# A change to a kernel

A Trainium2 kernel in Tile for eight cores. Each change is traced through the code before it is run; then its result is given, and at the end why.

## The inputs

From the reference program:

~~~python
kernel_name = 'mk_seq_preln_d1_jaxref_r8_ccb9d7'
~~~

The reference program's inputs, by name, type and shape, before any split over the cores:

~~~text
L0_attn_x: bfloat16 [4, 256, 256]
L0_attn_wq: bfloat16 [2048, 256]
L0_attn_wk: bfloat16 [512, 256]
L0_attn_wv: bfloat16 [512, 256]
L0_attn_wo: bfloat16 [256, 2048]
L0_ffn_W1: bfloat16 [1024, 256]
L0_ffn_W2: bfloat16 [256, 1024]
L0_ffn_W3: bfloat16 [1024, 256]
~~~

## The kernel

This version passes the check below.

~~~python
import itertools
import numpy as np
import ml_dtypes
import concourse.bass as bass
from concourse import mybir
from concourse.libnrt import PhysicalAddress
from concourse.replica_groups import get_dma_mask_from_physical, logical_to_physical_core_id
BF = mybir.dt.bfloat16
F32 = mybir.dt.float32
AF = mybir.ActivationFunctionType
ALU = mybir.AluOpType
def input_shard_spec():
    g = ("core_b", "hbm")
    every = ("core_a", "core_b", "hbm")
    return {
        "L0_attn_x": ("core_a", None, None),
        "L0_attn_wq": (g, None),
        "L0_attn_wk": (g, None),
        "L0_attn_wv": (g, None),
        "L0_attn_wo": (None, g),
        "L0_ffn_W1": (every, None),
        "L0_ffn_W2": (every, None),
        "L0_ffn_W3": (every, None),
    }
def _hadamard(n):
    h = np.ones((1, 1), np.float32)
    while h.shape[0] < n:
        h = np.block([[h, h], [h, -h]])
    return h
def _constants():
    bf = ml_dtypes.bfloat16
    c = {}
    pos = np.arange(256, dtype=np.float64)
    inv = 1.0 / 10000.0 ** (np.arange(0, 128, 2, dtype=np.float64) / 128)
    ang = np.concatenate([inv, inv])[:, None] * pos[None, :]
    c["trig"] = np.concatenate([np.cos(ang), np.sin(ang)], axis=1)
    h8 = _hadamard(8)
    mix = np.zeros((32, 4, 2, 8, 32), np.float32)
    for g in range(2):
        for al in range(4):
            for a in range(8):
                mix[:, al, g, a, :] = h8[a, 2 * al + g] * np.eye(32) / 32.0
    fold = np.zeros((128, 144), np.float32)
    for r in range(8):
        for p in range(16):
            for twice in range(2):
                fold[16 * r + p, 64 * twice + 32 * (r // 4) + p + 16] = 1.0
    c["late"] = np.concatenate([mix.reshape(128, 512), _hadamard(128), fold, fold / 4.0], axis=1)
    diff = pos[None, :] - pos[:128, None]
    masks = np.zeros((8, 128, 1024), np.float64)
    for core in range(8):
        for h in range(4):
            lam = 2.0 ** (-8.0 * (4 * (core % 4) + h + 1) / 16)
            masks[core, :, 256 * h:256 * h + 256] = np.where(diff >= 0, np.exp(-lam * np.maximum(diff, 0)), 0.0)
    c["mask"] = masks
    return {k: np.ascontiguousarray(v).astype(bf) for k, v in c.items()}
def kernel(tc, ins, outs):
    nc = tc.nc
    consts = {k: nc.inline_tensor(v, name="kc_" + k) for k, v in _constants().items()}
    pid = nc.sync.partition_id()
    groups = [list(range(8))]
    x_in = ins["L0_attn_x"]
    out_rows = outs[0].rearrange("b s d -> (b s) d")
    with (
        tc.sbuf_pool(name="sb", bufs=1) as sb,
        tc.psum_pool(name="ps", bufs=1) as ps,
    ):
        def S(shape, dt, name):
            return sb.tile(shape, dt, name=name)
        ring = itertools.cycle(range(6))
        def P(shape, dt, name, bank=None):
            bank = next(ring) if bank is None else bank
            return ps.tile(shape, dt, name=name, tag=f"bank{bank}", bufs=1)
        x_sb = [S([128, 2, 256], BF, f"x_sb{b}") for b in range(2)]
        xp = [S([128, 2, 256], BF, f"xp{b}") for b in range(2)]
        part = [S([128, 2, 256], BF, f"part{b}") for b in range(2)]
        parts = [S([128, 2, 256], BF, f"parts{b}") for b in range(2)]
        fino = [S([128, 128], BF, f"fino{b}") for b in range(2)]
        fin = [[S([128, 2, 256], BF, f"fin{b}{pair}") for pair in range(2)] for b in range(2)]
        ident_t = S([128, 128], BF, "ident")
        ident = ident_t[:]
        trig_t = S([128, 2, 256], BF, "trig")
        trig = trig_t[:]
        late = S([128, 928], BF, "late")
        mix = late[:, 0:512].rearrange("p (g c) -> p g c", g=2)
        had = late[:, 512:640]
        fold = late[:, 640:784]
        fold4 = late[:, 784:928]
        core_t = S([128, 1024], BF, "core_t")
        mask = core_t[:].rearrange("p (h c) -> p h c", h=4)
        wq = S([128, 4, 256], BF, "wq")
        wk = S([128, 256], BF, "wk")
        wv = S([128, 256], BF, "wv")
        wo = S([128, 2, 512], BF, "wo")
        w1 = S([128, 256], BF, "w1")
        w3 = S([128, 256], BF, "w3")
        w2 = S([128, 2, 128], BF, "w2")
        agi = S([128, 512], BF, "agi")
        ag = S([128, 8, 512], BF, "ag")
        ag2 = S([128, 8, 256], BF, "ag2")
        hid = [S([128, 8, 64], BF, f"hid{b}") for b in range(2)]
        xc2 = [S([128, 256], BF, f"xc2{b}") for b in range(2)]
        dg = [S([128, 64], BF, f"dg{b}") for b in range(2)]
        agi2 = S([128, 256], BF, "agi2")
        half = S([128, 4], F32, "half")
        warm = S([128, 128], BF, "warm")
        wqT = S([128, 2, 4, 128], BF, "wqT")
        wkT = S([128, 2, 128], BF, "wkT")
        wvT = S([128, 2, 128], BF, "wvT")
        woT = S([128, 4, 256], BF, "woT")
        xnT = S([128, 2, 512], BF, "xnT")
        ET = mybir.EngineType
        with (
            tc.collective(
                replica_groups=groups, shared_outs=[t[:] for t in (ag, ag2, *xp, *parts, *fin[0], *fin[1])], sems=9
            ) as cc,
            tc.manual_schedule(engines={ET.PE, ET.Activation, ET.DVE, ET.Pool, ET.SP}),
        ):
            sems = iter(cc.sems)
            def send(dst, src, **kw):
                sem = next(sems)
                inc = cc.remote_dma_broadcast_einops(dst, src, remote_sem=sem, **kw)
                cc.wait_inc(sem, inc, acquire=[dst])
            pending = {}
            def send_piece(key, dsts, piece, src, last, **kw):
                if key not in pending:
                    pending[key] = [next(sems), 0]
                pending[key][1] += cc.remote_dma_broadcast_einops(piece, src, remote_sem=pending[key][0], **kw)
                if last:
                    cc.wait_inc(*pending[key], acquire=[d[:] for d in dsts])
            nc.vector.memset(warm[:], 0.0)
            for b in range(2):
                nc.vector.memset(xc2[b][64:128], 0.0)
                nc.vector.memset(dg[b][64:128], 0.0)
            nc.vector.memset(wk[:, 0:1], 0.0)
            nc.vector.memset(half[:], -0.5)
            nc.sync.dma_start(out=x_sb[0][:], in_=x_in[0].rearrange("(h p) d -> p h d", p=128))
            nc.scalar.dma_start(out=wk[:], in_=ins["L0_attn_wk"][:, :])
            nc.scalar.preload_act_table_set("silu_and_others")
            wq_in = ins["L0_attn_wq"].rearrange("(h e) d -> e h d", e=128)
            for hp in range(2):
                nc.sync.dma_start(out=wq[:, 2 * hp:2 * hp + 2], in_=wq_in[:, 2 * hp:2 * hp + 2])
            nc.sync.dma_start(out=x_sb[1][:], in_=x_in[1].rearrange("(h p) d -> p h d", p=128))
            nc.sync.dma_start(out=wv[:], in_=ins["L0_attn_wv"][:, :])
            for c in range(2):
                nc.sync.dma_start(out=trig_t[:, c], in_=consts["trig"][:, 256 * c:256 * c + 256])
            my_mask = consts["mask"][bass.ds(pid, 1)].rearrange("o p c -> (o p) c")
            for c in (slice(0, 512), slice(512, 1024)):
                nc.sync.dma_start(out=core_t[:, c], in_=my_mask[:, c])
            nc.gpsimd.memset(ident, 1.0)
            nc.gpsimd.affine_select(
                out=ident, in_=ident, pattern=[[-1, 128]], compare_op=ALU.is_equal, fill=0.0, base=0,
                channel_multiplier=1,
            )
            nc.gpsimd.dma_start(out=w1[:], in_=ins["L0_ffn_W1"][:, :])
            nc.gpsimd.dma_start(out=w3[:], in_=ins["L0_ffn_W3"][:, :])
            nc.gpsimd.dma_start(
                out=w2[:], in_=ins["L0_ffn_W2"].rearrange("d (a g p) -> (d a) g p", g=2, p=128)
            )
            nc.gpsimd.dma_start(out=late[:], in_=consts["late"][:, :])
            def clear(b, pair):
                nc.gpsimd.memset(fin[b][pair][:], 0.0)
            clear(0, 0)
            clear(0, 1)
            for k in range(2):
                nc.sync.dma_start(out=wo[:, k], in_=ins["L0_attn_wo"][128 * k:128 * k + 128, :])
            spin_t = P([128, 512], F32, "spin", bank=6)
            def spin(n, cols=128):
                for _ in range(n):
                    nc.tensor.matmul(spin_t[:, 0:cols], warm[:], warm[:, 0:cols], start=True, stop=True)
            mv_t = S([128, 4, 2], F32, "mv")
            ve_t, rs_t, rsq_t = [S([128, 4], F32, n) for n in ("ve", "rs", "rsq")]
            ln = []
            for b in range(2):
                two = slice(2 * b, 2 * b + 2)
                ln.append(dict(
                    st=S([128, 2, 6], F32, f"st{b}"), mv=mv_t[:, two], rs=rs_t[:, two], rs2=rsq_t[:, two],
                    xn=S([128, 2, 256], BF, f"xn{b}"), nm=S([128, 1], F32, f"nm{b}"),
                ))
            def ln1_stats(b, hs=(0, 1)):
                t = ln[b]
                for h in hs:
                    nc.vector.bn_stats(out=t["st"][:, h, :], in_=x_sb[b][:, h, :])
            def ln1_aggr(b, h):
                t = ln[b]
                nc.vector.bn_aggr(out=t["mv"][:, h, :], in_=t["st"][:, h, :])
            def ln1_mean(b):
                junk = S([128, 256], BF, f"junk{b}")
                nc.scalar.activation(
                    junk[:], x_sb[b][:, 1, :], AF.Identity, scale=-1.0 / 256, accum_out=ln[b]["nm"][:]
                )
            def ln1_scales():
                nc.gpsimd.tensor_scalar(out=ve_t[:], in0=mv_t[:, :, 1], scalar1=1e-5, scalar2=None, op0=ALU.add)
                nc.gpsimd.tensor_tensor(out=rs_t[:], in0=ve_t[:], in1=half[:], op=ALU.pow)
                nc.gpsimd.tensor_tensor(out=rsq_t[:], in0=rs_t[:], in1=rs_t[:], op=ALU.mult)
            def ln1_center(b):
                t = ln[b]
                nc.vector.tensor_scalar(
                    out=t["xn"][:, 0, :], in0=x_sb[b][:, 0, :], scalar1=t["mv"][:, 0, 0:1], scalar2=None,
                    op0=ALU.subtract,
                )
                mean, op = (t["nm"][:], ALU.add) if b == 0 else (t["mv"][:, 1, 0:1], ALU.subtract)
                nc.vector.tensor_scalar(
                    out=t["xn"][:, 1, :], in0=x_sb[b][:, 1, :], scalar1=mean, scalar2=None, op0=op
                )
            def x_transpose(b, pX):
                for h in range(2):
                    for dh in range(2):
                        nc.tensor.transpose(
                            pX[dh][:, 128 * h:128 * h + 128], ln[b]["xn"][:, h, 128 * dh:128 * dh + 128], ident
                        )
            kr = [S([128, 2, 256], BF, f"kr{b}") for b in range(2)]
            qr = [S([128, 2, 4, 256], BF, f"qr{b}") for b in range(2)]
            kk = [S([128, 2, 256], BF, f"kk{b}") for b in range(2)]
            qq = [S([128, 4, 256], BF, f"qq{b}") for b in range(2)]
            v = [S([128, 2, 128], BF, f"v{b}") for b in range(2)]
            def proj_k(b):
                pk = P([128, 256], F32, f"pk{b}")
                for dh in range(2):
                    nc.tensor.matmul(
                        pk[:], wkT[:, dh], xnT[:, dh, 256 * b:256 * b + 256], start=dh == 0, stop=dh == 1
                    )
                nc.scalar.copy(kk[b][:, 0], pk[:])
                nc.scalar.copy(kk[b][0:64, 1], pk[64:128])
                nc.scalar.mul(kk[b][64:128, 1], pk[0:64], -1.0)
            def proj_q(b, hp):
                proj_q_out(b, hp, proj_q_mm(b, hp))
            def proj_q_mm(b, hp):
                pq = P([128, 2, 256], F32, f"pq{b}{hp}")
                for u in range(2):
                    for dh in range(2):
                        nc.tensor.matmul(
                            pq[:, u], wqT[:, dh, 2 * hp + u], xnT[:, dh, 256 * b:256 * b + 256],
                            start=dh == 0, stop=dh == 1,
                        )
                return pq
            def proj_q_out(b, hp, pq):
                nc.scalar.copy(qq[b][:, 2 * hp:2 * hp + 2], pq[:])
            def proj_v(b):
                pv = P([128, 2, 128], F32, f"pv{b}")
                for jt in range(2):
                    for dh in range(2):
                        c = 256 * b + 128 * jt
                        nc.tensor.matmul(
                            pv[:, jt], xnT[:, dh, c:c + 128], wvT[:, dh], start=dh == 0, stop=dh == 1
                        )
                return pv
            def proj_v_out(b, pv):
                for jt in range(2):
                    nc.scalar.mul(v[b][:, jt], pv[:, jt], ln[b]["rs2"][:, jt:jt + 1])
            kcs = [[S([128, 2, 256], BF, f"k{n}{b}") for n in "cs"] for b in range(2)]
            def rope_k(b):
                kc, ks = kcs[b]
                for m in range(2):
                    for n in range(2):
                        nc.vector.tensor_tensor(out=kcs[b][n][:, m], in0=kk[b][:, m], in1=trig[:, n], op=ALU.mult)
                nc.vector.tensor_tensor(out=kr[b][:, 0], in0=kc[:, 0], in1=ks[:, 1], op=ALU.subtract)
                nc.vector.tensor_tensor(out=kr[b][:, 1], in0=kc[:, 1], in1=ks[:, 0], op=ALU.add)
            def rope_q(b, hp, n, eng):
                u = slice(2 * hp, 2 * hp + 2)
                eng.tensor_tensor(
                    out=qr[b][:, n, u], in0=qq[b][:, u], in1=trig[:, n:n + 1, :].to_broadcast([128, 2, 256]),
                    op=ALU.mult,
                )
            p0 = [S([128, 4, 256], BF, f"p0{b}") for b in range(2)]
            p1 = [S([128, 4, 128], BF, f"p1{b}") for b in range(2)]
            oT = [S([128, 4, 256], BF, f"oT{b}") for b in range(2)]
            s0 = {}
            def scores_mm(b, hp, bank=None, ns=(0, 1)):
                u = slice(2 * hp, 2 * hp + 2)
                if 0 in ns:
                    s0[b, hp] = P([128, 2, 256], F32, f"s0{b}{hp}", bank=bank)
                for n in ns:
                    nc.tensor.matmul(s0[b, hp][:], kr[b][:, n, 0:128], qr[b][:, n, u], start=n == 0, stop=n == 1)
            def scores_mask(b, hp):
                u = slice(2 * hp, 2 * hp + 2)
                nc.vector.tensor_tensor(out=p0[b][:, u], in0=s0[b, hp][:], in1=mask[:, u], op=ALU.mult)
            def scores_late(b):
                s1 = P([128, 4, 128], F32, f"s1{b}")
                for n in range(2):
                    nc.tensor.matmul(
                        s1[:], kr[b][:, n, 128:256], qr[b][:, n, :, 128:256], start=n == 0, stop=n == 1
                    )
                if b == 0:
                    s1c = S([128, 4, 128], BF, f"s1c{b}")
                    nc.scalar.copy(s1c[:], s1[:])
                    return lambda: nc.gpsimd.tensor_tensor(out=p1[b][:], in0=s1c[:], in1=mask[:, :, 0:128], op=ALU.mult)
                else:
                    for u in (slice(0, 2), slice(2, 4)):
                        nc.vector.tensor_tensor(out=p1[b][:, u], in0=s1[:, u], in1=mask[:, u, 0:128], op=ALU.mult)
            po = {}
            def values_a(b, hps=(0, 1)):
                for hp in hps:
                    po[b, hp] = P([128, 2, 256], F32, f"po{b}{hp}")
                    nc.tensor.matmul(
                        po[b, hp][:], v[b][:, 0], p0[b][:, 2 * hp:2 * hp + 2], start=True, stop=False
                    )
            def values_b(b, hps=(0, 1)):
                for hp in hps:
                    nc.tensor.matmul(
                        po[b, hp][:, :, 128:256], v[b][:, 1], p1[b][:, 2 * hp:2 * hp + 2], start=False, stop=True
                    )
            def values_out(b):
                if b == 0:
                    for h in range(4):
                        nc.scalar.copy(oT[b][:, h], po[b, h // 2][:, h % 2])
                else:
                    nc.scalar.copy(oT[b][:, 0:2], po[b, 0][:])
                    nc.vector.tensor_copy(oT[b][:, 2:4], po[b, 1][:])
            py = {}
            def out_proj_mm(b, t, hs):
                n = 1 + t
                for c in range(n):
                    cols = slice(256 // n * c, 256 // n * (c + 1))
                    if 0 in hs:
                        py[b, t, c] = P([128, 256 // n], F32, f"py{b}{t}{c}")
                    for h in hs:
                        nc.tensor.matmul(
                            py[b, t, c][:], oT[b][:, h, 128 * t:128 * t + 128], woT[:, h, cols],
                            start=h == 0, stop=h == 3,
                        )
            def out_proj(b, t, hs=range(4)):
                out_proj_mm(b, t, hs)
                rs = ln[b]["rs"][:, t:t + 1]
                if t == 0:
                    nc.vector.tensor_scalar(out=part[b][:, t], in0=py[b, t, 0][:], scalar1=rs, scalar2=None, op0=ALU.mult)
                else:
                    nc.vector.tensor_scalar(
                        out=part[b][:, t, 0:128], in0=py[b, t, 0][:], scalar1=rs, scalar2=None, op0=ALU.mult
                    )
                    nc.scalar.mul(part[b][:, t, 128:256], py[b, t, 1][:], rs)
            def exchange(b, t):
                send(parts[b][:, t], part[b][:, t], rearrange="R (S p) f -> S (R p) f")
            w2v = ag2[:].rearrange("p r (a d) -> p r a d", a=8)
            xcT = [S([128, 2, 64], BF, f"xcT{b}") for b in range(2)]
            xn2T = [S([128, 2, 64], BF, f"xn2T{b}") for b in range(2)]
            px = [None, None]
            gates = {}
            def fold_x(b):
                px[b] = P([128, 256], F32, f"px{b}", bank=tail["px"][b])
                for t in range(2):
                    nc.tensor.matmul(
                        px[b][:], fold4[:, 16 - 16 * t:144 - 16 * t], xp[b][:, t], start=t == 0, stop=False
                    )
            def fold_in(b):
                for t in range(2):
                    nc.tensor.matmul(
                        px[b][:], fold[:, 16 - 16 * t:144 - 16 * t], parts[b][:, t], start=False, stop=t == 1
                    )
            ln2_t = []
            for b in range(2):
                ln2_t.append((
                    S([128, 6], F32, f"st2{b}"), S([128, 2], F32, f"mv2{b}"), S([128, 1], F32, f"rv2{b}"),
                    xc2[b], dg[b],
                ))
            def ln2_stats(b):
                nc.vector.bn_stats(out=ln2_t[b][0][:], in_=px[b][:])
            def ln2_aggr(b):
                nc.vector.bn_aggr(out=ln2_t[b][1][:], in_=ln2_t[b][0][:])
            rs2 = [S([128, 1], F32, f"rs2{b}") for b in range(2)]
            def ln2_root(b):
                _, mv2, rv2, _, _ = ln2_t[b]
                nc.vector.tensor_scalar(out=rv2[:], in0=mv2[:, 1:2], scalar1=1e-5, scalar2=None, op0=ALU.add)
                nc.gpsimd.tensor_tensor(out=rs2[b][:], in0=rv2[:], in1=half[:, 0:1], op=ALU.pow)
            def ln2_center(b):
                _, mv2, _, xc2, _ = ln2_t[b]
                nc.scalar.activation(xc2[0:64], px[b][0:64], AF.Identity, bias=mv2[0:64, 0:1], scale=-1.0)
            def ln2_diag(b):
                nc.vector.tensor_scalar(
                    out=dg[b][0:64], in0=ident[0:64, 0:64], scalar1=rs2[b][0:64], scalar2=None, op0=ALU.mult
                )
            def ln2_turn(b, plain):
                xc2, dg = ln2_t[b][3:5]
                key = "pC" if plain else "pN"
                if key not in gates:
                    gates[key] = P([128, 2, 2, 64], F32, key, bank=tail[key])
                pN = gates[key][:, b]
                for dh in range(2):
                    nc.tensor.matmul(
                        pN[:, dh], xc2[:, 128 * dh:128 * dh + 128], ident[:, 0:64] if plain else dg[:],
                        start=True, stop=True,
                    )
            def ln2_turned(b, plain):
                dst, src = (xcT if plain else xn2T)[b][:], gates["pC" if plain else "pN"][:, b]
                if plain:
                    nc.scalar.mul(dst, src, -1.0)
                else:
                    nc.vector.tensor_scalar(out=dst, in0=src, scalar1=-1.0, scalar2=None, op0=ALU.mult)
            def ffn_up(b, n, some=range(8)):
                src = (xn2T, xcT)[n][b]
                width = 4 if b or n else 8
                for a in some:
                    if a % width == 0:
                        pg = P([128, width, 64], F32, f"pg{b}{n}{a}", bank=tail["pg"][b][n][a // width])
                        for lo in range(0, width, 4):
                            gates[b, n, a + lo] = pg[:, lo:lo + 4]
                    for dh in range(2):
                        c = 256 * n + 128 * dh
                        nc.tensor.matmul(
                            gates[b, n, a // 4 * 4][:, a % 4], ag[:, a, c:c + 128], src[:, dh],
                            start=dh == 0, stop=dh == 1,
                        )
            sg = [S([128, 8, 64], BF, f"sg{b}") for b in range(2)]
            def ffn_silu(b, lo, hi):
                nc.scalar.activation(sg[b][:, lo:hi], gates[b, 0, lo], AF.Silu)
            lin = [S([128, 8, 64], BF, f"lin{b}") for b in range(2)]
            def ffn_lin(b, lo, copy):
                copy(lin[b][:, lo:lo + 4], gates[b, 1, lo])
            def ffn_mix(b, lo, hi):
                nc.vector.tensor_tensor(
                    out=hid[b][:, lo:hi], in0=sg[b][:, lo:hi], in1=lin[b][:, lo:hi], op=ALU.mult
                )
            xr = [S([128, 128], F32, f"xr{b}") for b in range(2)]
            def keep_x(b):
                for c in range(2):
                    some = slice(64 * c, 64 * c + 64)
                    nc.scalar.copy(xr[b][some], px[b][some, 128 * c:128 * c + 128])
            pf = {}
            def ffn_down(b):
                pf[b] = P([128, 4, 32], F32, f"pf{b}", bank=tail["pf"][b])
                for a in range(8):
                    for c in range(2):
                        nc.tensor.matmul(
                            pf[b][64 * c:64 * c + 64], hid[b][:, a], w2v[:, 4 * c:4 * c + 4, a, :],
                            start=a == 0, stop=a == 7,
                        )
            def ffn_out(b):
                nc.vector.scalar_tensor_tensor(
                    out=fino[b][:], in0=pf[b][:].rearrange("p r d -> p (r d)"), scalar=rs2[b][:], in1=xr[b][:],
                    op0=ALU.mult, op1=ALU.add,
                )
            def gather():
                recv = [next(sems) for _ in range(2)]
                for arm in tc.SwitchCoreId([ET.Pool], n=128):
                    rank = arm.logical % 8
                    to = PhysicalAddress.from_phys(
                        logical_to_physical_core_id(arm.logical - rank, arm.node_id_4), node_id=arm.node_id_4
                    )
                    mask = get_dma_mask_from_physical(arm.pa.phys, to.phys)
                    lanes = [1 << k for k in range(16) if mask >> k & 1]
                    for b in range(2):
                        moves = []
                        for c in range(2):
                            for pair in range(2):
                                for t in range(2):
                                    p = 64 * c + 32 * pair + 16 * t
                                    dst = fin[b][pair][16 * rank:16 * rank + 16, t, 128 * c:128 * c + 128]
                                    moves.append(bass.RemoteDMATransfer(
                                        dma_engine_mask=lanes[len(moves)], srcs=[fino[b][p:p + 16]],
                                        dsts=[bass.Dst(dst, rid=to.rid, pnc=to.pnc, write_sem=recv[b].sem)],
                                    ))
                        cc.remote_dma_fused(moves)
                    for b in range(2):
                        if rank == 0:
                            cc.wait_inc(recv[b], 64, acquire=[t[:] for t in fin[b]])
            def store(b):
                for pair in range(2):
                    base = 512 * pair + 256 * b
                    queue = nc.scalar if b == 0 and pair == 1 else nc.sync
                    queue.dma_start(
                        out=out_rows[base:base + 256].rearrange("(h p) d -> p h d", p=128), in_=fin[b][pair][:]
                    )
            spin(21)
            ln1_mean(0)
            ln1_stats(0, [0])
            ln1_aggr(0, 0)
            ln1_center(0)
            pK = P([128, 2, 128], BF, "pK")
            pT = [P([128, 2, 2, 128], BF, f"pT{hp}") for hp in range(2)]
            def turn_wq(hp):
                for dh in range(2):
                    for u in range(2):
                        nc.tensor.transpose(
                            pT[hp][:, dh, u, :], wq[:, 2 * hp + u, 128 * dh:128 * dh + 128], ident
                        )
            turn_wq(0)
            for dh in range(2):
                nc.tensor.transpose(pK[:, dh, :], wk[:, 128 * dh:128 * dh + 128], ident)
            nc.scalar.copy(wkT[:], pK[:])
            pX = [P([128, 256], BF, f"pX0{dh}") for dh in range(2)]
            x_transpose(0, pX)
            ln1_stats(0, [1])
            ln1_stats(1, [0])
            ln1_aggr(0, 1)
            nc.scalar.copy(xnT[:, 0, 0:256], pX[0][:])
            nc.vector.tensor_copy(xnT[:, 1, 0:256], pX[1][:])
            nc.scalar.copy(wqT[:, :, 0:2], pT[0][:])
            ln1_stats(1, [1])
            turn_wq(1)
            nc.scalar.copy(wqT[:, 0, 2:4], pT[1][:, 0])
            proj_k(0)
            ln1_aggr(1, 0)
            ln1_aggr(1, 1)
            ln1_center(1)
            pq00 = proj_q_mm(0, 0)
            pX1 = P([128, 2, 256], BF, "pX1")
            x_transpose(1, [pX1[:, 0], pX1[:, 1]])
            nc.scalar.copy(xnT[:, :, 256:512], pX1[:])
            nc.vector.tensor_copy(wqT[:, 1, 2:4], pT[1][:, 1])
            pVW = P([128, 6, 128], BF, "pVW", bank=7)
            def turn_ffn(w, at):
                for dh in range(2):
                    nc.tensor.transpose(pVW[:, at + dh], w[:, 128 * dh:128 * dh + 128], ident)
            turn_ffn(wv, 0)
            proj_q_out(0, 0, pq00)
            proj_q(0, 1)
            turn_ffn(w1, 2)
            turn_ffn(w3, 4)
            proj_k(1)
            proj_q(1, 0)
            proj_q(1, 1)
            ln1_scales()
            clear(1, 1)
            for b in range(2):
                send_piece(
                    "x", xp, xp[b][:], x_sb[b][:], b == 1, rearrange="R (S p) t f -> S (R p) t f"
                )
            rope_k(0)
            rope_q(0, 0, 0, nc.vector)
            rope_q(0, 0, 1, nc.vector)
            rope_q(0, 1, 0, nc.vector)
            rope_q(0, 1, 1, nc.gpsimd)
            scores_mm(0, 0)
            nc.scalar.copy(wvT[:], pVW[:, 0:2])
            pO = P([128, 4, 2, 128], BF, "pO", bank=6)
            for h in range(4):
                for k in range(2):
                    nc.tensor.transpose(pO[:, h, k], wo[:, k, 128 * h:128 * h + 128], ident)
            nc.scalar.copy(agi[:], pVW[:, 2:6].rearrange("p a c -> p (a c)"))
            scores_mm(0, 1)
            rope_k(1)
            rope_q(1, 0, 0, nc.vector)
            rope_q(1, 1, 0, nc.vector)
            scores_mask(0, 0)
            clear(1, 0)
            rope_q(1, 0, 1, nc.gpsimd)
            late0_mask = scores_late(0)
            pv0 = proj_v(0)
            rope_q(1, 1, 1, nc.gpsimd)
            scores_mm(1, 0)
            pv1 = proj_v(1)
            send(ag[:], agi[:], repeat="R p f -> S p R f")
            late0_mask()
            proj_v_out(0, pv0)
            scores_mask(0, 1)
            scores_mm(1, 1, bank=7, ns=[0])
            values_a(0, [0])
            scores_mm(1, 1, ns=[1])
            proj_v_out(1, pv1)
            scores_mask(1, 0)
            scores_mask(1, 1)
            scores_late(1)
            values_a(0, [1])
            nc.scalar.copy(woT[:, 0:2], pO[:, 0:2].rearrange("p h k c -> p h (k c)"))
            nc.scalar.copy(woT[:, 2:4], pO[:, 2:4].rearrange("p h k c -> p h (k c)"))
            values_b(0)
            values_out(0)
            values_a(1)
            values_b(1, [0])
            out_proj_mm(0, 0, [0])
            values_b(1, [1])
            values_out(1)
            y = [next(ring) for _ in range(6)]
            tail = dict(
                px=[y[0], y[1]], pN=y[2], pC=7, pg=[[[y[3]], [y[4], 6]], [[y[4], y[0]], [y[5], 6]]], pf=[7, y[2]],
            )
            out_proj(0, 0, [1, 2, 3])
            exchange(0, 0)
            out_proj(0, 1)
            exchange(0, 1)
            out_proj(1, 0)
            exchange(1, 0)
            out_proj(1, 1)
            exchange(1, 1)
            fold_x(0)
            fold_in(0)
            ln2_stats(0)
            ln2_aggr(0)
            pM = P([128, 256], F32, "pM", bank=7)
            for g in range(2):
                nc.tensor.matmul(pM[:], w2[:, g], mix[:, g], start=g == 0, stop=g == 1)
            wm = S([128, 256], BF, "wm")
            nc.scalar.copy(wm[:], pM[:])
            ln2_center(0)
            ln2_root(0)
            fold_x(1)
            fold_in(1)
            ln2_stats(1)
            pH = P([128, 256], F32, "pH", bank=6)
            nc.tensor.matmul(pH[:], had, wm[:], start=True, stop=True)
            nc.scalar.copy(agi2[:], pH[:])
            send(ag2[:], agi2[:], repeat="R p f -> S p R f")
            ln2_turn(0, True)
            ln2_turned(0, True)
            ln2_diag(0)
            ln2_aggr(1)
            ln2_turn(0, False)
            ln2_root(1)
            ln2_center(1)
            ln2_turned(0, False)
            keep_x(0)
            ffn_up(0, 1)
            ln2_turn(1, True)
            ffn_up(0, 0, range(7))
            ln2_diag(1)
            ln2_turned(1, True)
            ffn_lin(0, 0, nc.scalar.copy)
            ffn_lin(0, 4, nc.vector.tensor_copy)
            ln2_turn(1, False)
            ffn_up(0, 0, range(7, 8))
            ln2_turned(1, False)
            for lo in (0, 4):
                ffn_silu(0, lo, lo + 4)
                ffn_mix(0, lo, lo + 4)
            ffn_up(1, 1)
            ffn_lin(1, 0, nc.scalar.copy)
            ffn_lin(1, 4, nc.vector.tensor_copy)
            ffn_up(1, 0)
            ffn_silu(1, 0, 4)
            ffn_silu(1, 4, 8)
            keep_x(1)
            ffn_down(0)
            ffn_mix(1, 0, 4)
            ffn_mix(1, 4, 8)
            ffn_out(0)
            ffn_down(1)
            ffn_out(1)
            gather()
            store(0)
            store(1)
~~~

## The check

Each version is built for the chip and then run in the instruction-level simulator with its race detector on. The run must end, and the outputs must be finite and agree with the reference within bounds. A version can fail by a data race, a semaphore race, a deadlock, NaN or inf, wrong values, a read of memory that it has not written, or a refusal by the build. The simulator fills memory that was never written with NaN and refuses most reads of bytes that still belong to an earlier tile. Tile gives a tile its slot at its first write; tiles of one tag take their slots in the order in which the code first writes them, while other ready work may be reordered; a deadlock over slots is found when the kernel is built.

## Change 1, to the kernel above

~~~diff
--- before.py
+++ after.py
@@ -3,8 +3,6 @@
 import ml_dtypes
 import concourse.bass as bass
 from concourse import mybir
-from concourse.libnrt import PhysicalAddress
-from concourse.replica_groups import get_dma_mask_from_physical, logical_to_physical_core_id
 BF = mybir.dt.bfloat16
 F32 = mybir.dt.float32
 AF = mybir.ActivationFunctionType
@@ -112,7 +110,7 @@
         ET = mybir.EngineType
         with (
             tc.collective(
-                replica_groups=groups, shared_outs=[t[:] for t in (ag, ag2, *xp, *parts, *fin[0], *fin[1])], sems=9
+                replica_groups=groups, shared_outs=[t[:] for t in (ag, ag2, *xp, *parts, *fin[0], *fin[1])], sems=12
             ) as cc,
             tc.manual_schedule(engines={ET.PE, ET.Activation, ET.DVE, ET.Pool, ET.SP}),
         ):
@@ -158,10 +156,6 @@
                 out=w2[:], in_=ins["L0_ffn_W2"].rearrange("d (a g p) -> (d a) g p", g=2, p=128)
             )
             nc.gpsimd.dma_start(out=late[:], in_=consts["late"][:, :])
-            def clear(b, pair):
-                nc.gpsimd.memset(fin[b][pair][:], 0.0)
-            clear(0, 0)
-            clear(0, 1)
             for k in range(2):
                 nc.sync.dma_start(out=wo[:, k], in_=ins["L0_attn_wo"][128 * k:128 * k + 128, :])
             spin_t = P([128, 512], F32, "spin", bank=6)
@@ -424,35 +418,21 @@
                             pf[b][64 * c:64 * c + 64], hid[b][:, a], w2v[:, 4 * c:4 * c + 4, a, :],
                             start=a == 0, stop=a == 7,
                         )
+            sent = cc.sems[11]
             def ffn_out(b):
                 nc.vector.scalar_tensor_tensor(
                     out=fino[b][:], in0=pf[b][:].rearrange("p r d -> p (r d)"), scalar=rs2[b][:], in1=xr[b][:],
                     op0=ALU.mult, op1=ALU.add,
                 )
-            def gather():
-                recv = [next(sems) for _ in range(2)]
-                for arm in tc.SwitchCoreId([ET.Pool], n=128):
-                    rank = arm.logical % 8
-                    to = PhysicalAddress.from_phys(
-                        logical_to_physical_core_id(arm.logical - rank, arm.node_id_4), node_id=arm.node_id_4
-                    )
-                    mask = get_dma_mask_from_physical(arm.pa.phys, to.phys)
-                    lanes = [1 << k for k in range(16) if mask >> k & 1]
-                    for b in range(2):
-                        moves = []
-                        for c in range(2):
-                            for pair in range(2):
-                                for t in range(2):
-                                    p = 64 * c + 32 * pair + 16 * t
-                                    dst = fin[b][pair][16 * rank:16 * rank + 16, t, 128 * c:128 * c + 128]
-                                    moves.append(bass.RemoteDMATransfer(
-                                        dma_engine_mask=lanes[len(moves)], srcs=[fino[b][p:p + 16]],
-                                        dsts=[bass.Dst(dst, rid=to.rid, pnc=to.pnc, write_sem=recv[b].sem)],
-                                    ))
-                        cc.remote_dma_fused(moves)
-                    for b in range(2):
-                        if rank == 0:
-                            cc.wait_inc(recv[b], 64, acquire=[t[:] for t in fin[b]])
+                for pair in range(2):
+                    dst = fin[b][pair]
+                    for c in range(2):
+                        send_piece(
+                            ("fin", b, pair), [dst], dst[:, :, 128 * c:128 * c + 128],
+                            fino[b][64 * c + 32 * pair:64 * c + 32 * pair + 32],
+                            c == 1, repeat="R (t p) f -> S (R p) t f", sizes={"t": 2, "p": 16},
+                            local_sem=sent if b == 0 and pair == 1 else None,
+                        )
             def store(b):
                 for pair in range(2):
                     base = 512 * pair + 256 * b
@@ -510,7 +490,6 @@
             proj_q(1, 0)
             proj_q(1, 1)
             ln1_scales()
-            clear(1, 1)
             for b in range(2):
                 send_piece(
                     "x", xp, xp[b][:], x_sb[b][:], b == 1, rearrange="R (S p) t f -> S (R p) t f"
@@ -532,7 +511,6 @@
             rope_q(1, 0, 0, nc.vector)
             rope_q(1, 1, 0, nc.vector)
             scores_mask(0, 0)
-            clear(1, 0)
             rope_q(1, 0, 1, nc.gpsimd)
             late0_mask = scores_late(0)
             pv0 = proj_v(0)
@@ -623,8 +601,11 @@
             ffn_mix(1, 0, 4)
             ffn_mix(1, 4, 8)
             ffn_out(0)
+            store(0)
             ffn_down(1)
             ffn_out(1)
-            gather()
-            store(0)
+            cc.wait_inc(
+                sent, 2 * nc.gpsimd.remote_dma_broadcast_local_sem_inc, acquire_for_writing=[fino[0][:]],
+                block_collective=True,
+            )
             store(1)
~~~

### Trace

1. The hunks, in order.
- Imports: `PhysicalAddress`, `get_dma_mask_from_physical` and `logical_to_physical_core_id` go.
- `sems=9` becomes `sems=12`.
- `clear` and its calls `clear(0, 0)`, `clear(0, 1)` go. These are Pool memsets of `fin`.
- `gather` goes, together with its `SwitchCoreId`, fused remote DMAs and `wait_inc(recv[b], 64, ...)`. `sent = cc.sems[11]` appears, and `ffn_out` gains four `send_piece` calls per `b`.
- `clear(1, 1)` goes, before the `x` sends.
- `clear(1, 0)` goes, after `scores_mask(0, 0)`.
- At the tail, `store(0)` moves before `ffn_down(1)`, and a final `cc.wait_inc(sent, 2 * ..., block_collective=True)` stands before `store(1)`.

2. Names. Do the removed imports leave a user behind? All three names occur only inside `gather`, which is gone. `bass` is still used by `bass.ds`, and `itertools` by `ring`. `send_piece` is defined before `ffn_out`, and `sent` is bound before `ffn_out` is called. Nothing calls `gather` or `clear` any more.

3. Semaphore count. `next(sems)` runs in program order: `"x"` takes 0 (one key for both trips of `b`), `ag` takes 1, the four `exchange` calls take 2 to 5, and `ag2` takes 6. Then `("fin",0,0)` takes 7, `("fin",0,1)` 8, `("fin",1,0)` 9 and `("fin",1,1)` 10. That is 11 taken from the iterator, indices 0 to 10. Index 11 is reached only by `cc.sems[11]`. No two streams share a semaphore, and 12 are asked for. The old sum was 7 plus two `recv`, which is 9 and matches the old constant.

4. Shapes of the send. For `b=0, pair=0, c=0` the source is `fino[0][0:32]`, shape [32,128], and the destination is `fin[0][0][:, :, 0:128]`, shape [128,2,128]. In `R (t p) f -> S (R p) t f` with t=2 and p=16, (t p)=32 and f=128; R=8 gives (R p)=128. For `pair=1, c=0` the source rows are 32:64; for `pair=0, c=1` rows 64:96 and columns 128:256; for `pair=1, c=1` rows 96:128. All fit.

5. Does this map equal the removed one? The old source row was `p = 64 * c + 32 * pair + 16 * t`, for 16 rows, going to `fin[b][pair][16 * rank:16 * rank + 16, t, 128 * c:...]`. The new row 64c+32pair+16t+p' goes to partition 16R+p', slot t, the same columns. With R as the sending core the placement is identical. The difference is that all eight receivers S get it, not only rank 0.

6. Coverage without the clears. The memsets had filled `fin` on cores that received nothing. Is any byte of `fin` now unwritten when `store` reads it? Per tile: eight senders × 16 partitions = 128, t covers both slots, and c=0,1 covers 256 columns. The wait is emitted at `c == 1`, on the sum of both returned increments, with `acquire=[d[:] for d in dsts]`. Every core acquires the whole tile, so no NaN fill is read.

7. Do the removed clears carry an ordering that the remote writes needed? They were the only earlier writers of `fin`; with them gone, a peer's early write meets no local access except the stores, which stand behind the acquire. `fin` remains in `shared_outs`. Each tile is sent once per core, so no second write crosses a store.

8. Semaphore race on two DMAs with one counter. The Trainium skill, in its DMA page, warns that an intermediate value of a semaphore shared by in-flight DMAs does not tell which has landed. Here `pending[key][1]` accumulates over c=0 and c=1, and only the full sum is awaited. A full sum needs all contributions, so neither DMA can stand in for the other.

9. The same question for `sent`. `local_sem=sent if b == 0 and pair == 1 else None` marks exactly two calls: (0,1,c=0) and (0,1,c=1). The wait is for `2 * nc.gpsimd.remote_dma_broadcast_local_sem_inc`. If each call is one broadcast, the total equals the wait. Could the (t p) split of the source partitions make one call into two broadcasts, giving four increments? The lowering of `remote_dma_broadcast_einops` is not printed. The printed lines show one call per piece and a constant for one broadcast, so the count agrees as written; this remains the least certain place.

10. The DMA page also warns that an SBUF-side pattern may step partitions only in its leading dimension. The pattern here views 32 source partitions as t × p, and the passing `x` send splits source partitions as (S p). Whether the helper emits separate moves per t is not printed. The pattern names `sizes` explicitly, so the split is stated rather than left to be inferred, and no printed line emits an illegal access pattern directly.

11. Deadlock. The order on Pool for `b=0`: send pair 0 twice, wait, send pair 1 twice, wait; then the same for `b=1`; then wait on `sent`. Suppose each wait blocks Pool. Every core issues its own pair 0 sends before waiting for pair 0, so all eight waits can be met; pair 1 follows likewise. The source `fino[0]` depends on `pf[0]`, `rs2[0]` and `xr[0]`, whose Pool producer `ln2_root` is earlier in program order. `fino[1]` needs `ffn_down(1)` on PE and `rs2[1]`, also earlier. No Pool instruction feeding a peer stands behind a wait that needs it.

12. The moved `store(0)`. Its pair 1 half goes on the ACT queue. Does any ACT instruction behind it feed `b=1`? `keep_x(1)` and both `ffn_silu(1, ...)` calls are earlier, `ffn_mix(1, ...)` is on DVE, `ffn_down(1)` on PE, and `ffn_out(1)` computes on DVE. None is left behind it. On SP the remaining items are `store(0)` pair 0 and `store(1)`. The `fin[0]` reads follow the acquires made inside `ffn_out(0)`.

13. Writes to `fino` while sends read it. `fino[0]` and `fino[1]` are separate tiles, each written once, before its sends. `acquire_for_writing=[fino[0][:]]` precedes no later write. The PSUM banks in `tail` and the slot order are untouched, and SBUF use does not grow.

14. Values. Formerly ranks 1 to 7 stored zeros; now all eight store the full output. Does the check combine the cores by addition? The output rule is not printed. A comparison of rank 0 or of replicated copies holds, because rank 0's values are those of step 5. Addition is nowhere indicated by the code, and the old memsets are explained by the need to store written bytes.

15. Weighing. The changed paths close on coverage, ordering, semaphore totals and queue order. The riskiest new access is the broadcast into `fin` without a prior clear, closed by `cc.wait_inc(*pending[key], acquire=[d[:] for d in dsts])`. The residual doubt is the helper's handling of the (t p) split and the count on `sent`. The forecast is a pass.

Verdict before the run: it passes the check (chance of passing: 75 in 100).

### Result

The version passed the check.

## Why change 1 passed

A near version failed with a data race:

~~~text
concourse.bass_interp.WorkerRaceCondition: Worker process crashed during simulation: 1 (exit code 1)
Worker 1 raised bass_rust.RaceCondition: Multi-core race on fin00_112: prior op issued by core 0, current op issued by core 1 (detected on core 0)
WRITE(fin00_112) without proper synchronization with prior op WRITE(fin00_112) that updates collective_7_88 to 8, but this WRITE only waited on collective_7_88 >= 0.
[cut]
~~~

From that version to this one (the hunks that bear on the fault; 6 others are left out):

~~~diff
--- before.py
+++ after.py
@@ -431,25 +425,13 @@
                     op0=ALU.mult, op1=ALU.add,
                 )
-            def gather():
-                recv = [next(sems) for _ in range(2)]
-                for arm in tc.SwitchCoreId([ET.Pool], n=128):
-                    rank = arm.logical % 8
-                    to = PhysicalAddress.from_phys(
-                        logical_to_physical_core_id(arm.logical - rank, arm.node_id_4), node_id=arm.node_id_4
-                    )
-                    mask = get_dma_mask_from_physical(arm.pa.phys, to.phys)
-                    lanes = [1 << k for k in range(16) if mask >> k & 1]
-                    for b in range(2):
-                        moves = []
-                        m8 = 0
-                        for l in lanes[:8]: m8 |= l
-                        moves.append(bass.RemoteDMATransfer(
-                                    dma_engine_mask=m8, srcs=[fino[b][0:64]],
-                                    dsts=[bass.Dst(fin[b][0][0:64,0,0:128], rid=to.rid, pnc=to.pnc, write_sem=recv[b].sem)],
-                                ))
-                        cc.remote_dma_fused(moves)
-                    for b in range(2):
-                        if rank == 0:
-                            cc.wait_inc(recv[b], 64, acquire=[t[:] for t in fin[b]])
+                for pair in range(2):
+                    dst = fin[b][pair]
+                    for c in range(2):
+                        send_piece(
+                            ("fin", b, pair), [dst], dst[:, :, 128 * c:128 * c + 128],
+                            fino[b][64 * c + 32 * pair:64 * c + 32 * pair + 32],
+                            c == 1, repeat="R (t p) f -> S (R p) t f", sizes={"t": 2, "p": 16},
+                            local_sem=sent if b == 0 and pair == 1 else None,
+                        )
             def store(b):
                 for pair in range(2):
~~~

The easiest place to break is eight cores pushing into one `fin` tile with nothing ordering the pushes. What holds is disjointness: `repeat="R (t p) f -> S (R p) t f"` with p=16 puts sender R on partitions 16R to 16R+15. `dst[:, :, 128 * c:128 * c + 128]` separates the two pieces, and t takes both slots, so 8 × 16 partitions, 2 slots and 2 × 128 columns are each written once. The stores wait through `acquire=[d[:] for d in dsts]` on the sum of both pieces.

The near version drops the rank from its destination. Every arm sends `fino[b][0:64]` to `fin[b][0][0:64,0,0:128]` on the target core, so eight senders write the same bytes. The message names the pair: a WRITE of `fin00_112` by core 0, and one by core 1 that waited only on `collective_7_88 >= 0`. Index 7 is the first `recv` there. A shared semaphore counts such writes but orders none of them. The replaced kernel's own `gather` was safe through `16 * rank:16 * rank + 16`.

The deciding rule, unordered writes by two cores to the same bytes, comes from the message; the disjointness comes from the code.

On a chip. No chip run of this version is shown, and a pass in the simulator leaves that open.

The trace in hindsight. The forecast was right. Step 5 decided it: sender R to partition 16R+p', which keeps the senders apart; step 6 closes the coverage.

Step 7: "Each tile is sent once per core" is loose: each core sends its share of each tile in two pieces, c=0 and c=1, to disjoint columns. Each byte is still written once, so the step's conclusion stands.

Step 11: "send pair 0 twice, wait" is false as a Pool order: those `wait_inc` calls only declare a count and hold no engine. Only the last one, with `block_collective=True`, runs as a Pool wait, after all eight sends.

The pass shows, for the simulator, that the `sent` wait of step 9 is met and that the (t p) split of step 10 is accepted; both rested on unprinted lowering. Step 14's output rule was a guess; the pass shows the outputs are accepted.

To carry over. When per-rank remote writes are replaced by a broadcast into a shared buffer, check that the sender's index selects disjoint destination bytes, and that the pieces together fill the buffer before its clears are dropped.
